# A change to a kernel

A Trainium2 kernel in raw Bass. Each change is traced through the code before it is run; then its result is given, and at the end why.

## The inputs

From the reference program:

~~~python
kernel_name = 'mk_perceiver_d1_seqx_r4_9be328'
~~~

The reference program's inputs, by name, type and shape:

~~~text
x: float32 [16, 64, 256]
ctx_1024: float32 [16, 1601, 256]
L0_xattn_Wq: float32 [256, 256]
L0_xattn_bq: float32 [256]
L0_xattn_Wk: float32 [256, 256]
L0_xattn_bk: float32 [256]
L0_xattn_Wv: float32 [256, 256]
L0_xattn_bv: float32 [256]
L0_xattn_Wo: float32 [256, 256]
L0_xattn_bo: float32 [256]
L0_attn_Wqkv: float32 [256, 768]
L0_attn_bqkv: float32 [768]
L0_attn_Wout: float32 [256, 256]
L0_attn_bout: float32 [256]
L0_ffn_wg: float32 [256, 8]
L0_ffn_W: float32 [8, 256, 256]
L0_ffn_b: float32 [8, 256]
~~~

## The kernel

This version passes the check below. Parts that the changes do not touch are left out, as marked.

~~~python
import numpy as np
import concourse.bass as bass
from concourse import mybir
from contextlib import ExitStack
P = 128
D = 256
KT = D // P
HEADS = 16
DH = D // HEADS
B = 16
SQ = 64
SK = 1601
NCH = -(-SK // P)
SKP = SK + SK % 2
LAST = SK - (NCH - 1) * P
HP = HEADS // 2
TILES = B * SQ // P
E = 8
CAP = B * SQ // E
EPS = 1e-5
VW = 66
OW = 65
NPAR = 4
NSB = 2
FRONTS, LANES = 3, 2
LAST_SLOT_FRONT = 5
SPOT_BATCH = 4
BY_SLOT = 5
SLOT_PARTS = 6
GROUPS = ((0, 3), (3, 5), (5, 6), (6, 7), (7, 8))
SLOTS = E * CAP
SEL = 72
C_ID, C_TRI, C_MASK, C_J, C_DESC, C_ROPE = 0, 128, 256, 264, 266, 274
NCONST = C_ROPE + 2 * DH
NPIECE = -(-SK // 512)
KUNITS = KT * NPIECE
VUNITS = -(-NCH // 2)
NREAL = KUNITS + VUNITS
# ... lines 39 to 45 stand in the diff
    if b == 0:
        return FIRST_ORDER
    return EVEN_ORDER if b % 2 == 0 and b < B - 2 else ODD_ORDER
KV_BASE = [sum(len(kv_order(a)) for a in range(b)) for b in range(B + 1)]
KV_AT = {(b, u): KV_BASE[b] + n for b in range(B) for n, u in enumerate(kv_order(b))}
KV_BANK = {x: (n if n < KV_BASE[1] else n - KV_BASE[1]) % (4 if n < KV_BASE[1] else 2) for x, n in KV_AT.items()}
KV_BEFORE = {x: max((n for y, n in KV_AT.items() if n < KV_AT[x] and KV_BANK[y] == KV_BANK[x]), default=-1) for x in KV_AT}
FIRST_V = next(u for u in ODD_ORDER if u >= KUNITS)
def act_frees(b, u):
    return u in (NREAL, NREAL + 2) or (b == 0 and KUNITS <= u < NREAL)
HIGHS = [x for x in KV_AT if x[1] < NREAL and not act_frees(*x)]
HIGH_AT = {x: n for n, x in enumerate(HIGHS)}
FREE_AT = {x: sum(act_frees(*y) == act_frees(*x) for y, m in KV_AT.items() if m <= n) for x, n in KV_AT.items()}
SHIFT_POS = [25, NM - 1]
PE_PROGRAM = [
    ("KKKKKKKKKKKKKmmKmmKmKmKmmKmKmKmmKmKmmmKKmmKmKmmKmKmmKKmmKmKmmsKmsmsKmsmsKmwsmswmwsKsmswmwwmKmsswmKwm"
     "wssmKsmswmwswmsmKsmsmwwsmswmwsmsKmwmsswmKmwwwswswwwswsKmmsswwmKsmswwKmssmKwwmssmwwmKmmsKmmswKmmssKwm"
     "swsmwwmswsKmsmwKmsKmsswmwmKmsswwKmwwwmKwsmKsKmswsmwwsmsKmmssKwmwsmswwmKswmwmwwssKmsmKmwswmmsKmsswwmm"
     "sKsmmswwwsKmKmsswmwmKswmmKmswKswwwmwKswKswwsmmKsmmsKmsmsKwmwwswwmsmKsKwsmKssmKswswmmKmmwwssmKswmmwKm"
     "swwswmswmwwssmKwswmmsKmmwKmKwwmwwswKsKssKsKssmwmKmwsmswwmsmKmwswwmwsmKswmsKmwssmwmKmsmKwsmsmwwwssmKm"
     "wmsswwKmssKmmKmsmwwKmmwwwwKwwsmKsKssKmswsmKmswswmmKmsKsmwwmsKKmmsKswsmmwwswsmwmsKmKmswmKswswmmwsKwms"
     "wwsmwKsmmKsmmsKmmwwwwKwswmwKsswKssmKmssmwKsmwwmssmwKswmmwswsmwKswwsmmKmmKssKmmwwsswwmwmKwmsKsmwwmssK"
     "msmKmmsKmwwmKwmswwKmwsKssKsmsmwKwmssmKswsKwmmswwwmswmKsmsKmsswwwmmswsKmwmKmKmsmKwwsmswwmKswswmmsKmss"
     "wmKmmsKmmwwKwwwsmwKsswKswsmKsmmsKsmwswwwmsmsKmKwmswmwwsmswwKmssmKmwswsmKswmwmKmmswKmsKmmsswwmwsmsKms"
     "mKmmwwwKwwswmwKsswKssmmKmwssmKswmswwmsKsmKswwmmsswwKwsmwsKwwmsmKwmssmKsmmKmwmsKwwsmsmwKwmmssKmKmmKmm"
     "wwwsKwmswKswsKwswKmmssKwssmwwwsmwswmsmKmswwsmKsmwKsmmKmKwmswmsmKmswmwsmsKwwmwmKmssmKmssmKwwmmwwssKww"
     "wmKswmKssKsmmwswsKmssmwwmwsswmKmssmKwmwwwsswmwKsKsmsmKsmKsmmKmmwwwKmsswmwwwKwsmsmKmssmKmsmKmmwwwKwww"
     "msKssKswwsKmsmsKmwsmKmwsmwsmwwwKsmmsKmwsmswwwmsmKsswmmKmswsmwKmswwmsmsKsmKsmmwKsmsKmKwwwmwwmwKmwswKs"
     "wsmwmsKsmsKssmKmwmwwsmwwsKswmmswsKmwsmswwmKswmsmwsKmmKmsswwmwsKmmswKmwmKsswmKswwswmKmwKmmKswmKssmmws"
     "wwsmsKmsmsKwmmwsswmwwmswKwsmKmsmKmswsmmKmssmwwmwsmwswmsmKmwswsmwmsKmsmwswmsZmwswwsAwswwwwssOswsAwsww"
     "ssOswswwswswsswwswssswwsHsswwsJHswwsTJAVOTSVwwwwwSPPwHwwWJVAP2PTOoWSA2HOoJPPhVTHlWVJS2AToOhSPPhlWPl2"
     "PHAocWOJAV2OHToJhSHhlTlVJcVPTPSWSPP2Wo2PPoxhWlxghcxglx2gcogFhFlFFFFcFFFFFF", 1),
]
ACT_PROGRAM = [
    ("KKgKKKKKKKKKKKKKKgKKKKKKKKKKKKRKKReKeeeeKeKeeKeeKeeeeeeKKeeeeeeKeeReeKReeeKeKeeKeeKeeKeKeeKeKeeeegeK"
     "eKeeeKeKKeeRKRKeeeeKeeKeeKeKeeeKeeeKeeKeeKeeeKKeeKReKeKRKeeeKeKeeeKeKeeKKeeeKeKeeKeeKeeeegeeKeKeRKKR"
     "KeeKeeKeKeeKeeeeKeKeeKeeeKeeKeeKeeeKKeeKKRKeRKeeKeKeeKeeKeKKeKeeKeeeeeKKeeegeKeKeeeKeKRKeRKeeeKeeeKe"
     "KeeeKeeKeeKKeeeKeKeeKeKeKeeKKeRKReKeeeKeeKeKeeeKeKeeKeeKeeKeKeegeKeeKeeKeKRKeReKeeKeeKeKeeeKeeeKeKee"
     "KeKeKeeKeKeeeKeeKRKeRKeeKeeeKeeeKeKeeKeeKeeKeeKKeeKeegeKKeeKKReKeRKeeeKKeeKeeeeeKeKeKeKeKeeeKKeeKeee"
     "KeKeeKRKReeKeeKeeKeeeeeKeeKKeeKeKeKKeeegeKeeKeKKReKeReKeeKeeKeeKeeKeeeKeeKeeKeKeeKeeeKKeeKKeKReRKeee"
     "KeKeeeKKeeeeKeeeeKeKKeeeKeeKeKeKeKKeKReeRKeeeKeeKeeKeeKeKeeeKeKeeeeeZKeeeKeReeReeeAeeeeeAeeeeeeeeeee"
     "eeHeeeHeeBATVTBVEEPPHEEVA2PTPBAH2EEPfPHViBTV2ABTEEfPPifEEPi2PAHlAV2HBTffHiTiBElVEVPTPBEEPP2EE2PPxhfi"
     "xylhfxyixl2yyfhil", 1),
]
DVE_PROGRAM = [
    ("jKKKkKBzKkzKKCKmmmmmkmKmmjmmKmKmmKmKzmmKmKmmKmKmmKKmmKmKmKmKmmKmmmKmKmmmmKmKmmmmmKmmKmmmmmKmmKvKmmKm"
     "mkmKmmKmmmmKmKmmmKmjmmKKmmKmmammKmKKmKKmmmKvmKmmmmKKmmmmKmmKmmmmKmKmKmmKmmmKmKKaKmmKmmKvmmKmKmmKmzKm"
     "KmmmmKmammkjmmKmmKmKmmKmKKKvKKmmKmmmKmmmKKmmmKmmmmKmammKmmKmKmmKmmKmKKvKKmKmmmKmmKmmKzkmmaKmmmKmmKmK"
     "mjmmKmKmmmKmmKmKKKvmKmamKmKmmmmmKKmmmKmKmmmmKmKmKmmmKmmKmKKmKKmmKmvKmKmmmKmmzmmmKmKmmKmmjKmmKmKammmK"
     "mmKmKKKmKvmKmmKmmmmKmKkmmmKmKmammKmKmmKmmKmmmmKmKKKvmmKmmKmKmmKzmmmKamKmmmKmmKmmKjmmKKmmmKmmKmKKKKvm"
     "KmmmKmmmKKmmmKmmKmmKmmmmKKmmmKmmmaKmKKmKKmmvmmKKmmmmKmKmaKmmmKmmKmKmjmmKmKmmmKmmKmKKKKvmKmamKmmmmKmm"
     "KmmKmmmKmmmKmKmmKmmmKmKmKKmKmKmKmvmKmmmKKmmmmmaKmmKmKmmmKmKmKmmmKKmmKmKmKmmKvmmKmmKmKmmmmKmmmKmmmmmm"
     "KmKmmmKmaZpvppppXDXGDNpGLpNTLppTpXDGMMUUNaMMULUWvTXDxGWdNMgMLUUnXDGTNxLadgWTnMMUxUdXgDMnMUGUWN1xL3WX"
     "DdGTNgXDLGxdngNTnMMLU1UT3MMUUWMMUUWxdgnxdqg1nqWq31qxd3gnyyyy1yyffy3fyyffyyy", 1),
]
POOL_PROGRAM = [
    ("qcvccvvfqcfvvcvcvfccppppppppppppppppppccppcpcppppcpqppppfcpppcppcppppccpcppfpcpppppppppcppppppcppcpc"
     "ppppqcpppcpppccpppppppcpppppcpcppcpppppqcppppppccppcpppppccppppppcpppcppppqcppppppppppcccpppppppppcc"
     "pcpcppppqpppppppcppcpccppppcpppcppcpppcpppppcppppppppccpcpppppppppppppppppbbpprrtZbptrbIbtbIIbrRrRbt"
     "tRrrRtrsRsIsttssRRYYRggggYg", 1),
]
def program(parts):
    return "".join(letters * times for letters, times in parts)
def max_unit(m):
    half, nth = divmod(m, 4 * FULL + 1)
    if nth < 4 * FULL:
        return [(0, 4 * half + nth // FULL, nth % FULL)]
    rest = SK - FULL * 512
    return [(j * rest, 4 * half + j, FULL) for j in range(4)]
def q_at(hp):
    return 2 * (hp % 4) + hp // 4
def front_pos(m):
    return m + (m >= SHIFT_POS[0])
FRONT = [m for m in range(MUNITS)]
FRONT.insert(SHIFT_POS[0], MUNITS)
FRONT.append(MUNITS + 1)
BATCHES = range(B)
GPS_CHUNKS, LAST_GPS = list(range(NCH)), [3, 6, 9]
GPS_LOW = [(b, k) for b in BATCHES for k in range(NCH) if k in (GPS_CHUNKS if b < B - 1 else LAST_GPS)]
DVE_LOW = [(b, k) for b in BATCHES for k in range(NCH) if (b, k) not in GPS_LOW]
GPS_COUNT = {unit: n + 1 for n, unit in enumerate(GPS_LOW)}
DVE_COUNT = {unit: n + 1 for n, unit in enumerate(DVE_LOW)}
SPLIT = 801
def piece(n):
    return n * 512, min(512, SK - n * 512)
def keys_of(k):
    return k * P, (P if k < NCH - 1 else LAST)
ONES2 = float(np.array([0x3F803F80], np.uint32).view(np.float32)[0])
def wait(eng, sem, value):
    if value > 0:
        eng.wait_ge(sem, value)
def low_quarters(u):
    n0, nn = piece(u % NPIECE) if u < KUNITS else (2 * (u - KUNITS) * P, min(2 * P, SK - 2 * (u - KUNITS) * P))
    return 2 if n0 + nn <= SPLIT else 4
def build(nc, x, ctxT, wqT, wkT, wvT, bqk, woT, wqkv, wout, brows, wg, weT, be, consts, ones2, out):
    f32, bf16 = mybir.dt.float32, mybir.dt.bfloat16
    ALU, ACT, AX = mybir.AluOpType, mybir.ActivationFunctionType, mybir.AxisListType
    ctx = ExitStack()
    with ctx:
        def sb(name, shape, dt=f32):
            return ctx.enter_context(nc.sbuf_tensor(name, shape, dt))
        def sem(name):
            return ctx.enter_context(nc.semaphore(name))
        cst = sb("cst", [P, NCONST])
        ident, tri = cst[:, C_ID:C_ID + P], cst[:, C_TRI:C_TRI + P]
        mask8, jmask = cst[:, C_MASK:C_MASK + 8], cst[:, C_J:C_J + 2]
        desc, rope = cst[:, C_DESC:C_DESC + E], cst[:, C_ROPE:C_ROPE + 2 * DH]
        ident_bf = sb("ident_bf", [P, P], bf16)
        ones_bf, tri_bf = sb("ones_bf", [P, P], bf16), sb("tri_bf", [P, P], bf16)
        half_neg = sb("half_neg", [P, TILES])
        x_all = sb("x_all", [P, TILES * D])
        att_all = sb("att_all", [P, TILES * D])
        cbuf = [sb(f"cbuf{p}", [P, KT, SK]) for p in range(2)]
        clow = [sb(f"clow{p}", [P, KT, SKP], bf16) for p in range(2)]
        khigh = sb("khigh", [P, KT, SKP], bf16)
        klow = sb("klow", [P, KT, SKP], bf16)
        kstack = [sb(f"kstack{p}", [P, HP, SKP], bf16) for p in range(2)]
        vstack = [sb(f"vstack{p}", [P, NCH, HP, VW], bf16) for p in range(2)]
        qstack = [sb(f"qstack{p}", [P, HP, P], bf16) for p in range(2)]
        prob = [sb(f"prob{p}", [P, HP * P]) for p in range(NPAR)]
        plow = [sb(f"plow{p}", [P, HP * P], bf16) for p in range(NPAR)]
        maxes = sb("maxes", [P, HP, NPIECE])
        mwords = sb("mwords", [P, 96 + 3 * HP])
        mcell = mwords[:, 96:].rearrange("p (h c) -> p h c", c=3)
        mhalves = mcell.rearrange("p h c -> p (h c)").bitcast(bf16).rearrange("p (h c) -> p h c", c=6)
        mparts = [mwords[:, 3 * hp + 1:3 * hp + 99].bitcast(bf16)[:, 1::2] for hp in range(HP)]
        oparts = sb("oparts", [P, 2, 4, 64])
        orec = sb("orec", [P, 2, 4])
        w_f = [att_all[:, n * KT * D:(n + 1) * KT * D].rearrange("p (k n) -> p k n", k=KT) for n in range(2)]
        w_hi = [sb(f"w_hi{n}", [P, KT, D], bf16) for n in range(2)]
        w_lo = [sb(f"w_lo{n}", [P, KT, D], bf16) for n in range(2)]
        bcol = sb("bcol", [P, 2, KT])
        bvcol = sb("bvcol", [P, 2, KT])
        bq4 = sb("bq4", [P, KT])
        wq_sb = sb("wq_sb", [P, KT, D])
        h0 = sb("h0", [P, D])
        h0T = sb("h0T", [P, KT, P])
        qbd = [sb(f"qbd{n}", [P, 2 * KT, P], bf16) for n in range(2)]
        q_dram = nc.dram_tensor("q_blocks", [2, B, P, KT * P], bf16, kind="Internal").ap()
        st0 = sb("st0", [P, 6])
# ... lines 186 to 217 left out
        f_T = [carve(D, keys_rooms) for _ in lanes]
        f_x, f_rows = [carve(D, keys_rooms) for _ in lanes], [carve(D, keys_rooms) for _ in lanes]
        f_high, f_low = ([carve(D // 2, keys_rooms) for _ in lanes] for _ in range(2))
        dense = range(TILES - BY_SLOT)
        b_high, b_low = ([carve(D // 2) for _ in dense] for _ in range(2))
        sc, kbd_flat = ([carve(4 * D) for _ in lanes] for _ in range(2))
        vbd = [carve(2 * HP * 2 * (DH + 1)).rearrange("p (b h j d) -> p b h j d", b=2, h=HP, j=2) for _ in fronts]
        sqT = [carve(D) for _ in lanes]
        a2, res, h2 = ([carve(D) for _ in lanes] for _ in range(3))
        y = [carve(D) for _ in dense]
# ... lines 228 to 235 left out
        b_T = [carve_late(D) for _ in lanes]
# ... lines 237 to 248 left out
        group_of = lambda t: next(g for g, (a, b) in enumerate(GROUPS) if a <= t < b)
        x2_kept = [carve_late(D) for _ in range(BY_SLOT)] + [carve_late(D, 4) for _ in dense]
        back = [kbd_flat[2][:, n * D:(n + 1) * D] for n in range(4)] + [sc[2][:, 1, n * D:(n + 1) * D] for n in range(2)]
        slot_rows = [carve_late(2 * D, 1) for _ in range(E // 2)]
        s_high, s_low = ([carve_late(D, 1).bitcast(bf16).rearrange("p (n c) -> p n c", c=P) for _ in lanes] for _ in range(2))
# ... lines 254 to 256 left out
        zeros = att_all[:, (TILES - 1) * D:TILES * D]
        x2_of = lambda t: x2_kept[t]
        def lane_tiles(name, shape):
            return [sb(f"{name}_{n}", shape) for n in lanes]
        smax, srec = (lane_tiles(n, [P, HEADS]) + [carve_late(HEADS)] for n in ("smax", "srec"))
        stats, mv, ve, rs = ({a: lane_tiles(n + a, shape) for a in "12"} for n, shape in
                             (("stats", [P, 6]), ("mv", [P, 2]), ("ve", [P, 1]), ("rs", [P, 1])))
        for rows, n in ((stats, 6), (mv, 2), (ve, 1), (rs, 1)):
            rows["1"].append(carve_late(n))
        lg, ex, eq, keep, spare_row = (carve_late(TILES * E, 3).rearrange("p (t e) -> p t e", e=E) for _ in range(5))
        wgt = carve_late(len(dense) * E, 3).rearrange("p (t e) -> p t e", e=E)
        mask = sb("mask", [P, TILES, E], bf16)
        spot = sb("spot", [P, 1 + BY_SLOT])
        slot = carve_late(TILES).bitcast(mybir.dt.int32)
        kept, total, spare, weight, lmax, lsum, first, gate = (carve_late(TILES, 3) for _ in range(8))
        by_tile = lambda rows, a, b: rows[:, a:b].unsqueeze(2).to_broadcast([P, b - a, E])
        desc_of = lambda a, b: desc.unsqueeze(1).to_broadcast([P, b - a, E])
        ps_kv = ctx.enter_context(nc.psum_tensor("ps_kv", [P, 2, 512], f32))
        ps_front = ctx.enter_context(nc.psum_tensor("ps_front", [P, 2, 512], f32))
        ps_score = ctx.enter_context(nc.psum_tensor("ps_score", [P, NSB, 512], f32))
        ps_out = ctx.enter_context(nc.psum_tensor("ps_out", [P, 2, 512], f32))
        f_bank = [[pair[:, n, :] for n in range(2)] for pair in (ps_kv, ps_front, ps_score)]
        b_bank = [[ps_out[:, n, r * D:(r + 1) * D] for r in range(2)] for n in lanes]
        ld_ones, ld_ones2, qbd_hi_rdy, q_rdy = (sem(n) for n in ("ld_ones", "ld_ones2", "qbd_hi_rdy", "q_rdy"))
        ld_x, ld_x2, ld_c, ld_wk, ld_wv, ld_wq, ld_b, ld_t, ld_o, ld_row, ld_e = (
            sem("ld_" + n) for n in ("x", "x2", "c", "wk", "wv", "wq", "b", "t", "o", "row", "e"))
        ones_set, st0_rdy, mv0_rdy, var0_rdy, rs0_rdy, bq4_rdy = (
            sem(n) for n in ("ones_set", "st0_rdy", "mv0_rdy", "var0_rdy", "rs0_rdy", "bq4_rdy"))
        fills_set = sem("fills_set")
        h0_rdy, q_sent, w_rdy, c_first, kv_free_act, v0_rdy, v0_low = (
            sem(n) for n in ("h0_rdy", "q_sent", "w_rdy", "c_first", "kv_free_act", "v0_rdy", "v0_low"))
        c_loaded = [sem("c_loaded0"), sem("c_loaded1")]
        q_loaded = sem("q_loaded")
        k_stacked = [sem(f"k_stacked{hp}") for hp in range(HP)]
        clow_done = sem("clow_done")
        wk_high, clow_dve = sem("wk_high"), sem("clow_dve")
        kv_done, kv_free, high_done = sem("kv_done"), sem("kv_free"), sem("high_done")
        m_done, m_free = sem("m_done"), sem("m_free")
        max_done, shift_ready, shift_done, shift_copied = (
            sem(n) for n in ("max_done", "shift_ready", "shift_done", "shift_copied"))
        score_done, exp_done, pv_done = sem("score_done"), sem("exp_done"), sem("pv_done")
        plow_dve, plow_gps = sem("plow_dve"), sem("plow_gps")
        out_inverse, out_read, att_done = sem("out_inverse"), sem("out_read"), sem("att_done")
        ev = {n: sem("t_" + n) for n in (
            "bvrow", "c_ps", "crow", "xb", "attT_ps", "attT", "o_ps", "x1", "stats1", "agg1", "var1", "rs1", "res",
            "h1", "h1T_ps", "h1H", "h1L", "qk_ps", "v_ps", "v", "rot", "rT_ps", "qT", "kbd", "s_ps", "smax", "sub", "exp",
            "pT_ps", "pT", "pv_ps", "srec", "att2", "att2T_ps", "att2T", "w_ps", "x2", "stats2", "agg2", "var2", "rs2",
            "h2", "h2T_ps", "h2T", "h2H", "h2L", "lg_ps", "lg", "lmax", "lsub", "ranked", "first", "mask", "lsum", "ex",
            "gate", "loc_ps", "keep", "wgt", "e_ps", "y", "slot_part", "slot", "spot",
            "sT_ps", "sH", "sL", "s_ps2", "sy", "back")}
        out_sent = sem("t_out")
        zeros_set, zeros_sent, y_sent = (sem("t_" + n) for n in ("zeros", "zeros_sent", "y_sent"))
        scattered = [sem(f"t_scattered{n}") for n in lanes]
        x_loaded = [sem(f"t_x_loaded{n}") for n in range(E // 2)]
        gathered = [sem(f"t_gathered{n}") for n in range(BY_SLOT)]
        mask_rdy = sem("t_mask4")
        ld_be, picked_rdy, pick_rdy, bias_rdy, wrot_rdy, we_rdy, vbd_set = (
            sem("t_" + n) for n in ("ld_be", "picked", "pick", "bias", "wrot", "we", "vbd"))
        locations = lambda a, b: b_bank[(b - 1) % LANES][1][:, 0:(b - a) * E].rearrange("p (t e) -> p t e", e=E)
        block = ctx.enter_context(nc.Block())
        def high(a):
            return a.bitcast(bf16)[:, 1::2]
        def kv_bank(b, u):
            return (ps_kv, ps_out)[KV_BANK[b, u] // 2][:, KV_BANK[b, u] % 2, :]
        def wait_free(eng, units):
            for frees, done in ((False, kv_free), (True, kv_free_act)):
                wait(eng, done, max((FREE_AT[x] for x in units if act_frees(*x) == frees), default=0))
        def bank_users(b, u):
            return [x for x, n in KV_AT.items() if n == KV_BEFORE[b, u]]
        def v0_stage(u):
            return prob[(u - KUNITS) // 2][:, (u - KUNITS) % 2 * 512:(u - KUNITS) % 2 * 512 + 512]
        def query_unit(t, u):
            return (0, u) if t == 0 else (2 * (t - 1), u + 2)
        def query_tile(b, u):
            return b // 2 + (u - NREAL) // 2
        def c_high(par, k, n0, n):
            return cbuf[par][:, k, :].bitcast(bf16)[:, 2 * n0 + 1:2 * (n0 + n):2]
        def p_high(slot, c0, n):
            return prob[slot][:, :].bitcast(bf16)[:, 2 * c0 + 1:2 * (c0 + n):2]
        @block.sync
        def _(sp):
            for n0, n1 in ((0, SPLIT), (SPLIT, SK)):
                sp.dma_start(cbuf[0][:, :, n0:n1], ctxT[0].rearrange("(k p) n -> p k n", p=P)[:, :, n0:n1])\
                    .then_inc(c_loaded[0] if n0 else c_first, 16)
                if n0 == 0:
# ... lines 342 to 349 stand in the diff
            def send_queries(t):
                wait_free(sp, [query_unit(t, NREAL + 1)])
# ... lines 352 to 370 stand in the diff
                    wait(sp, kv_done, KV_BASE[b + 1])
                    sp.dma_start(cbuf[par][:, :, :], ctxT[b + 2].rearrange("(k p) n -> p k n", p=P))\
                        .then_inc(c_loaded[par], 16)
            send_queries(0)
            for b in BATCHES:
                keys(b)
                if 1 <= b <= E + BY_SLOT:
                    sp.wait_ge(zeros_set, 1)
                    empty = slot_x[(b - 1) * P:b * P, :] if b <= E else slot_y[SLOTS + (b - 1 - E) * P:SLOTS + (b - E) * P, :]
                    sp.dma_start(empty, zeros).then_inc(zeros_sent, 16)
                if b == B - 2:
                    sp.wait_ge(kv_done, KV_BASE[B - 1])
                    sp.dma_start(wo_sb, woT.rearrange("(k p) n -> p k n", p=P)).then_inc(ld_o, 16)
                    sp.dma_start(wout_sb, wout.rearrange("(k p) n -> p k n", p=P)).then_inc(ld_o, 16)
                    sp.dma_start(brow[:, 0, :], brows[D:2 * D].partition_broadcast(P)).then_inc(ld_row, 16)
                    sp.dma_start(brow[:, 1, :], brows[5 * D:6 * D].partition_broadcast(P)).then_inc(ld_row, 16)
            sp.wait_ge(kv_done, KV_BASE[B])
            for k in range(KT):
                sp.dma_start(we_sb[k].rearrange("p (e n) -> p e n", e=E),
                             weT.rearrange("e (k p) n -> k p e n", p=P)[k]).then_inc(ld_e, 16)
            for n in lanes:
                sp.wait_ge(scattered[n], 16 * len(range(n, BY_SLOT, LANES)))
            for p in range(E // 2):
                sp.dma_start(slot_rows[p].rearrange("p (e d) -> p e d", e=2),
                             slot_x[pair_rows(p), :].rearrange("(e p) d -> p e d", p=P))\
                    .then_inc(x_loaded[p], 16)
            for p in range(E // 2):
                sp.wait_ge(ev["sy"], p + 1)
                sp.dma_start(slot_y[pair_rows(p), :].rearrange("(e p) d -> p e d", p=P),
                             slot_rows[p].rearrange("p (e d) -> p e d", e=2)).then_inc(y_sent, 16)
            for t in range(BY_SLOT):
                sp.wait_ge(ev["back"], t + 1)
                sp.dma_start(out[t * P:t * P + P, :], back[t]).then_inc(out_sent, 16)
            for t in range(BY_SLOT, TILES):
                sp.wait_ge(ev["y"], E * (t - BY_SLOT + 1))
                sp.dma_start(out[t * P:t * P + P, :], y[t - BY_SLOT]).then_inc(out_sent, 16)
            sp.wait_ge(out_sent, 16 * TILES)
        @block.gpsimd
        def _(pool):
            nc.gpsimd.memset(ones_bf[:, :], 1.0).then_inc(ones_set, 1)
            nc.gpsimd.memset(bias3[:, :], 0.0).then_inc(ones_set, 1)
            nc.gpsimd.memset(half_neg[:, :], -0.5).then_inc(ones_set, 1)
            nc.gpsimd.memset(zeros, 0.0).then_inc(zeros_set, 1)
            pool.wait_ge(ones_set, 3)
            def query_norm(t):
                pool.wait_ge(var0_rdy, t + 1)
                nc.gpsimd.tensor_tensor(rs0[:, :], ve0[:, :], half_neg[:, 0:1], ALU.pow).then_inc(rs0_rdy, 1)
                pool.wait_ge(rs0_rdy, t + 1)
                if t:
                    pool.wait_ge(kv_done, KV_AT[query_unit(t - 1, NREAL)] + 1)
                nc.gpsimd.tensor_scalar(h0[:, :], x_all[:, t * D:(t + 1) * D], mv0[:, 0:1], rs0[:, :],
                                        ALU.subtract, ALU.mult).then_inc(h0_rdy, 1)
            query_norm(0)
            def low_context(b, quarter):
                par, k, (a, n) = b % 2, quarter % 2, ((0, SPLIT), (SPLIT, SK - SPLIT))[quarter // 2]
                if quarter == 0 and b >= 2:
                    pool.wait_ge(kv_done, KV_BASE[b - 1])
                if b == 0 and quarter < 2:
                    pool.wait_ge(c_first, 16)
                else:
                    pool.wait_ge(c_loaded[par], 16 * (b // 2 + 1))
                nc.gpsimd.tensor_tensor(clow[par][:, k, a:a + n], cbuf[par][:, k, a:a + n], c_high(par, k, a, n),
                                        ALU.subtract).then_inc(clow_done, 1)
            for quarter in range(3):
                low_context(0, quarter)
            for r in range(3):
                pool.dma_start(bias3[32 * r:32 * r + E, 2 * D:3 * D], be).then_inc(ld_be, 16)
                pool.dma_start(bias3[32 * r:32 * r + 1, 0:2 * D],
                               brows[2 * D:4 * D].rearrange("(p n) -> p n", p=1)).then_inc(ld_be, 16)
            pool.dma_start(bvcol[:, 0, :], brows[0:D].rearrange("(k p) -> p k", p=P),
                           allow_slow_non_contiguous=True).then_inc(ld_be, 16)
            pool.dma_start(bvcol[:, 1, :], brows[4 * D:5 * D].rearrange("(k p) -> p k", p=P),
                           allow_slow_non_contiguous=True).then_inc(ld_be, 16)
            pool.dma_start(wqkv_sb[:, :, :], wqkv.rearrange("(k p) n -> p k n", p=P)).then_inc(ld_t, 16)
            pool.dma_start(wg_sb[:, :, :], wg.rearrange("(k p) n -> p k n", p=P)).then_inc(ld_t, 16)
            def rotated(dst, src):
                nc.gpsimd.tensor_tensor(dst[..., 0:8], src[..., 0:8], src[..., 1:DH:2], ALU.subtract).then_inc(wrot_rdy, 1)
                nc.gpsimd.tensor_tensor(dst[..., 8:DH], src[..., 8:DH], src[..., 0:DH:2], ALU.add).then_inc(wrot_rdy, 1)
            def fold(n, contexts_done, values_done, chunks_done, norms_done):
                pool.wait_ge(clow_done, contexts_done)
# ... lines 451 to 477 left out
            def low_prob(b, k):
                _, n = keys_of(k)
# ... lines 480 to 506 left out
                        pool.wait_ge(vbd_set, FRONTS + 2 * n + j + 1)
            def first_constant(t):
                pool.wait_ge(ev["crow"], 1)
                x_rows = x_all[:, t * D:(t + 1) * D]
                nc.gpsimd.tensor_tensor(x_rows, x_rows, crow[:, 0, :], ALU.add).then_inc(ev["xb"], 1)
            def second_constant(t):
                n = t % FRONTS
                pool.wait_ge(ev["crow"], 2)
                pool.wait_ge(ev["x1"], t + 1)
                if t == 0:
                    pool.wait_ge(score_done, 2 * NCH * (B - 1))
                    pool.wait_ge(pv_done, NCH * (B - 1))
                wait(pool, ev["x2"], t + 1 - FRONTS)
                nc.gpsimd.tensor_tensor(res[n], f_x[n], crow[:, 1, :], ALU.add).then_inc(ev["res"], 1)
            def inverse_root(t, a):
                n = lane(t, a)
                pool.wait_ge(ev["var" + a], t + 1)
                nc.gpsimd.tensor_tensor(rs[a][n][:, :], ve[a][n][:, :], half_neg[:, 0:1], ALU.pow).then_inc(ev["rs" + a], 1)
            def low_rows(t):
                n = t % LANES
                pool.wait_ge(ev["h2T"], t + 1)
                pool.wait_ge(ev["h2H"], t - BY_SLOT + 1)
                d = t - BY_SLOT
                nc.gpsimd.tensor_tensor(flat3(b_low[d]), flat3(b_T[n]), flat3(b_high[d]), ALU.subtract).then_inc(ev["h2L"], 1)
            def rows_to_slots(t):
                if t == 0:
                    pool.wait_ge(zeros_sent, 16 * (E + BY_SLOT))
                pool.wait_ge(ev["h2"], t + 1)
                pool.wait_ge(ev["slot"], group_of(t) + 1)
                pool.indirect_dma_start(slot_x, bass.IndirectOffsetOnAxis(ap=slot[:, t:t + 1], axis=0), h2_kept[t], None)\
                    .then_inc(scattered[t % LANES], 16)
            def rows_back(t):
                if t == 0:
                    pool.wait_ge(zeros_sent, 16 * (E + BY_SLOT))
                    pool.wait_ge(y_sent, 16 * (E // 2))
                pool.indirect_dma_start(back[t], None, slot_y, bass.IndirectOffsetOnAxis(ap=slot[:, t:t + 1], axis=0))\
                    .then_inc(gathered[t], 16)
            def low_experts(quarter):
                k, a = quarter // 2, quarter % 2 * 4 * D
                pool.wait_ge(ld_e, 32)
                w = we_sb[k][:, a:a + 4 * D]
                nc.gpsimd.tensor_tensor(we_low[k][:, a:a + 4 * D], w, high(w), ALU.subtract).then_inc(we_rdy, 1)
            contexts = iter([(b, quarter) for b in BATCHES[1:] for quarter in range(4)])
            chunks, folds, roots = iter(GPS_LOW), iter(range(3 + KT)), iter(range(1, TILES))
            contexts_done, values_done, chunks_done, norms_done, values = 3, 0, 0, 1, iter(range(KUNITS, NREAL))
            tiles = {kind: iter(range(TILES)) for kind in "btrRI"}
            tiles.update(Y=iter(range(BY_SLOT, TILES)), s=iter(range(BY_SLOT)), g=iter(range(BY_SLOT)))
            for letter in program(POOL_PROGRAM):
                if letter == "c":
                    low_context(*next(contexts))
                    contexts_done += 1
                if letter == "f":
                    fold(next(folds), contexts_done, values_done, chunks_done, norms_done)
                if letter == "v":
                    first_values_low(next(values))
                    values_done += 1
                if letter == "q":
                    query_norm(next(roots))
                    norms_done += 1
                if letter == "p":
                    chunks_done += 1
                if letter == "p":
                    low_prob(*next(chunks))
                if letter == "Z":
                    rooms_empty()
                if letter == "b":
                    first_constant(next(tiles["b"]))
                if letter == "t":
                    second_constant(next(tiles["t"]))
                if letter == "r":
                    inverse_root(next(tiles["r"]), "1")
                if letter == "R":
                    inverse_root(next(tiles["R"]), "2")
                if letter == "Y":
                    low_rows(next(tiles["Y"]))
                if letter == "I":
                    low_experts(next(tiles["I"]))
                if letter == "s":
                    rows_to_slots(next(tiles["s"]))
                if letter == "g":
# ... lines 587 to 592 stand in the diff
                if t == 0:
                    pe.wait_ge(ld_c, 16)
                wait_free(pe, bank_users(b, u))
                for k in range(KT):
                    mm = nc.tensor.transpose(kv_bank(b, u)[:, k * P:(k + 1) * P], h0[:, k * P:(k + 1) * P], ident)
# ... lines 598 to 603 stand in the diff
                    for k in range(KT):
                        mm = nc.tensor.matmul(kv_bank(b, u)[:, 0:2 * KT * SQ]
                                              .rearrange("p (b o q) -> p b o q", b=2, o=KT)[:, :, o, :],
                                              wq_sb[:, k, o * P:(o + 1) * P],
                                              h0T[:, k, :].rearrange("p (b q) -> p b q", b=2),
                                              start=(k == 0), stop=(k == KT - 1), skip_group_check=True)
                mm.then_inc(kv_done, 1)
            def project(b, u):
                par = b % 2
                if b == 0:
                    pe.wait_ge(c_first, 16)
                if b or low_quarters(u) == 4:
                    pe.wait_ge(c_loaded[par], 16 * (b // 2 + 1))
                if low_quarters(u) == 2:
                    pe.wait_ge(clow_done, 4 * b - (b > 0) + 2)
                else:
                    pe.wait_ge(clow_done, 4 * b + 3)
                    pe.wait_ge(clow_dve, 1)
                if b == 0:
                    pe.wait_ge(w_rdy, 1 if u < KUNITS else 3)
                wait_free(pe, bank_users(b, u))
                ps = kv_bank(b, u)
                if u < KUNITS:
                    t, n = divmod(u, NPIECE)
                    n0, nn = piece(n)
                    terms = [(w, c, k) for k in range(KT) for w, c in ((w_hi, 0), (w_hi, 1), (w_lo, 0))]
                    for j, (w, c, k) in enumerate(terms):
                        rhs = clow[par][:, k, n0:n0 + nn] if c else c_high(par, k, n0, nn)
                        mm = nc.tensor.matmul(ps[:, 0:nn], w[0][:, k, t * P:(t + 1) * P], rhs,
                                              start=(j == 0), stop=(j == len(terms) - 1))
                else:
                    c0 = 2 * (u - KUNITS)
                    for a, c in enumerate(range(c0, min(c0 + 2, NCH))):
                        n0, nn = keys_of(c)
                        terms = [(w, hi, k) for k in range(KT) for w, hi in ((w_hi, 1), (w_lo, 1), (w_hi, 0))]
                        for j, (w, hi, k) in enumerate(terms):
                            lhs = c_high(par, k, n0, nn) if hi else clow[par][:, k, n0:n0 + nn]
                            mm = nc.tensor.matmul(ps[0:nn, a * D:(a + 1) * D], lhs, w[1][:, k, :],
                                                  start=(j == 0), stop=(j == len(terms) - 1))
                mm.then_inc(kv_done, 1)
            def bank_free(b, pos):
                b, pos = (b, pos - 2) if pos >= 2 else (b - 1, pos - 2 + NM)
                if pos in SHIFT_POS:
                    wait(pe, shift_copied, 2 * b + SHIFT_POS.index(pos) + 1)
                else:
                    wait(pe, m_free, MUNITS * b + pos - (pos > SHIFT_POS[0]) + 1)
            def max_scores(b, m):
                par = b % 2
                ps = ps_front[:, front_pos(m) % 2, :]
                bank_free(b, front_pos(m))
                if m == 0:
                    pe.wait_ge(q_loaded, 48 * (b + 1))
                for at, hp, n in max_unit(m):
                    n0, nn = piece(n)
                    if n == 0:
                        pe.wait_ge(k_stacked[hp], 48 * (b + 1))
                    mm = nc.tensor.matmul(ps[:, at:at + nn], qstack[par][0:96, q_at(hp), :],
                                          kstack[par][0:96, hp, n0:n0 + nn], start=True, stop=True)
                mm.then_inc(m_done, 1)
            def shift_rows(b, half):
                pe.wait_ge(shift_ready, 2 * b + half + 1)
                bank_free(b, SHIFT_POS[half])
                for j in range(4):
                    mm = nc.tensor.matmul(ps_front[0:98, SHIFT_POS[half] % 2, j * P:(j + 1) * P],
                                          mparts[4 * half + j], ident_bf[:, :], start=True, stop=True)
                mm.then_inc(shift_done, 1)
            def score_half(b, h):
                k, e = divmod(h, 2)
                n0, nn = keys_of(k)
                par = b % 2
                wait(pe, exp_done, 2 * NCH * b + h - NSB + 1)
                if k == 0:
                    pe.wait_ge(shift_copied, 2 * b + e + 1)
                if h == 0 and b == 0:
                    pe.wait_ge(fills_set, 3)
                    pe.wait_ge(ld_ones, 16)
                if h == 0 and b == 1:
                    pe.wait_ge(ld_ones2, 16)
                for j in range(4):
                    hp = 4 * e + j
                    mm = nc.tensor.matmul(ps_score[0:nn, h % NSB, j * P:(j + 1) * P],
                                          kstack[par][0:98, hp, n0:n0 + nn], qstack[par][0:98, q_at(hp), :],
                                          start=True, stop=True)
                mm.then_inc(score_done, 1)
            def weigh(b, k, half):
                par = b % 2
                n0, nn = keys_of(k)
                slot = (NCH * b + k) % NPAR
                if half == 0:
# ... lines 693 to 696 left out
                    if k == 0:
                        if b == 0:
                            wait_free(pe, [(0, u) for u in FIRST_ORDER])
                            pe.wait_ge(v0_low, VUNITS)
                        wait(pe, out_read, b)
                for part in range(2):
                    for hp in range(4 * half, 4 * half + 4):
                        o = ps_out[:, half, (hp % 4) * OW:(hp % 4 + 1) * OW]
                        lhs = plow[slot][0:nn, hp * P:(hp + 1) * P] if part else p_high(slot, hp * P, P)[0:nn]
                        mm = nc.tensor.matmul(o[:, 32 * part:OW], lhs, vstack[par][0:nn, k, hp, 32 * part:OW],
# ... lines 707 to 719 left out
            def product3(dst, rows_high, rows_low, w_high, w_low, biases=()):
                terms = [(rows, w, k) for k in range(KT)
                         for rows, w in ((rows_high, w_high), (rows_high, w_low), (rows_low, w_high))]
                for i, (rows, w, k) in enumerate(terms):
                    mm = nc.tensor.matmul(dst, rows[:, k, :], w(k), start=(i == 0), stop=(i == len(terms) - 1 and not biases),
                                          skip_group_check=True)
                for i, (cols, row, bias) in enumerate(biases):
# ... lines 727 to 729 left out
            def constants():
# ... lines 731 to 734 left out
                for a, w in enumerate((wo_sb, wout_sb)):
# ... lines 736 to 804 left out
            def self_columns(t):
# ... lines 806 to 810 left out
                for g, (a, b) in enumerate(GROUPS):
# ... lines 812 to 830 left out
            def counts(g):
                a, b = GROUPS[g]
                pe.wait_ge(ones_set, 3)
                pe.wait_ge(ev["mask"], g + 1)
                nc.tensor.matmul(locations(a, b), tri_bf[:, :], mask[:, a:b, :], start=True, stop=(b == 1), skip_group_check=True)
                for t in range(a, b):
                    for s in range(t):
                        mm = nc.tensor.matmul(locations(a, b)[:, t - a, :], ones_bf[:, :], mask[:, s, :], start=False,
# ... lines 839 to 877 left out
            tiles = {kind: iter(range(TILES)) for kind in "AOHJVTSW2ohl"}
            groups = iter(range(len(GROUPS)))
            halves = iter([(t, r) for t in range(TILES) for r in range(2)])
            pairs = iter([(t, pair) for t in range(BY_SLOT, TILES) for pair in range(E // 2)])
            columns, products = iter(range(E // 2)), iter(range(E // 2))
            for letter in program(PE_PROGRAM):
                if letter == "x":
                    slot_columns(next(columns))
                if letter == "g":
                    slot_experts(next(products))
# ... lines 888 to 938 left out
        def _(act):
            act.dma_start(x_all[:, 0:D], x[0:P, :]).then_inc(ld_x, 16)
# ... lines 941 to 956 left out
            def query_high(t):
                act.wait_ge(q_rdy, t + 1)
                wait(act, q_sent, 32 * t)
# ... lines 960 to 965 left out
            def high_part(b, u):
                par = b % 2
# ... lines 968 to 978 left out
                else:
# ... lines 980 to 984 left out
                    nc.scalar.copy(vstack[par][0:rows, c0:c0 + nch, :, 32:64],
                                   kv_bank(b, u)[0:rows, 0:nch * D].rearrange("p (c h d) -> p c h d", c=nch, h=HP))\
                        .then_inc(high_done, 1)
            def exponentials(b, h):
                k, e = divmod(h, 2)
                _, nn = keys_of(k)
# ... lines 991 to 997 left out
                nc.scalar.activation(prob[slot][0:nn, e * 512:e * 512 + 512], ps_score[0:nn, h % NSB, :], ACT.Exp)\
                    .then_inc(exp_done, 1)
            def copy_shift(b, half):
                act.wait_ge(shift_done, 2 * b + half + 1)
                nc.scalar.copy(qstack[b % 2][96:98, half::2, :],
# ... lines 1003 to 1060 left out
            query_tiles = iter(range(TILES))
            tiles = {kind: iter(range(TILES)) for kind in "AHVTB2fi"}
            groups = iter(range(len(GROUPS)))
            tiles.update(h=iter(range(BY_SLOT, TILES)), x=iter(range(E // 2)), y=iter(range(E // 2)))
            exps, copies = (iter([(t, r) for t in range(TILES) for r in range(2)]) for _ in range(2))
# ... lines 1066 to 1118 left out
        def _(dve):
# ... lines 1120 to 1122 left out
            def query_moments(t):
                if t < 2:
                    dve.wait_ge(ld_x2 if t else ld_x, 16)
                wait(dve, mv0_rdy, t)
                nc.vector.bn_stats(st0[:, :], x_all[:, t * D:(t + 1) * D]).then_inc(st0_rdy, 1)
# ... lines 1128 to 1161 left out
            def query_low(t):
# ... lines 1163 to 1165 left out
                wait(dve, q_sent, 32 * t)
# ... lines 1167 to 1188 left out
            def low_prob(b, k):
                _, nn = keys_of(k)
# ... lines 1191 to 1196 left out
            def low_part(b, u):
                par = b % 2
# ... lines 1199 to 1207 left out
                else:
# ... lines 1209 to 1211 left out
                    v = vstack[par][0:rows, c0:c0 + nch, :, :]
# ... lines 1213 to 1215 left out
            def maximum(b, m):
# ... lines 1217 to 1219 left out
                _, hp, n = unit[0]
                _, nn = piece(n)
# ... lines 1222 to 1259 left out
            def first_sum(t):
# ... lines 1261 to 1264 left out
                nc.vector.tensor_tensor(f_x[n], f_bank[n][1][:, 0:D], x_all[:, t * D:(t + 1) * D], ALU.add)\
# ... lines 1266 to 1393 left out
            queries = {kind: iter(range(kind != "j", TILES)) for kind in "kzj"}
            maxima = iter([(b, m) for b in BATCHES for m in range(MUNITS)])
            chunks, quotients, rows_of = iter(DVE_LOW), iter(BATCHES), iter(BATCHES)
            tiles = {kind: iter(range(TILES)) for kind in "XDGNLTWxdgn"}
            routed, weighed = iter(range(len(GROUPS))), iter(range(len(GROUPS)))
            tops, parts = (iter([(t, r) for t in range(TILES) for r in range(2)]) for _ in range(2))
            pairs = iter([(t, pair) for t in range(BY_SLOT, TILES) for pair in range(E // 2)])
# ... lines 1401 to 1438 left out
                    t = next(tiles["D"])
# ... lines 1440 to 1515 left out
~~~

## The check

Each version is built for the chip and then run in the instruction-level simulator with its race detector on. The run must end, and the outputs must be finite and agree with the reference within bounds. A version can fail by a data race, a semaphore race, a deadlock, NaN or inf, wrong values, a read of memory that it has not written, or a refusal by the build. The simulator fills memory that was never written with NaN and refuses most reads of bytes that still belong to an earlier tile. The race detector takes semaphore waits and drains, with what follows from them, as order. Queue order serves between TensorE's matmuls and transposes, except in the row-tile case below; on another engine it does not order a compute instruction's write after an earlier compute instruction's read, whatever the distance. It also counts as data races, when nothing orders them, two engines on one PSUM bank and 32-partition quadrant, reads included; two matmuls from different row tiles of one tiling mode into one bank and quadrant; and two Pool instructions in which different Q7 cores both read or both write the same 16 partitions, the cores being counted from each operand's start partition. A wait on an engine's compute instruction covers its earlier compute instructions. Most reads of SBUF or PSUM bytes last written under another tensor's name are refused, padding included.

## Change 1, to the kernel above

~~~diff
--- before.py
+++ after.py
@@ -39,7 +39,7 @@
 FULL = SK // 512
 MUNITS = 2 * (4 * FULL + 1)
 NM = MUNITS + 2
-FIRST_ORDER = [15, 16, 0, 1, 2, 3, 4, 5, 17, 6, 8, 9, 10, 11, 12, 7, 13, 18, 14]
+FIRST_ORDER = [15, 16, 0, 1, 2, 3, 4, 5, 6, 8, 9, 10, 17, 11, 12, 7, 13, 18, 14]
 EVEN_ORDER = [0, 1, 2, 3, 4, 5, 6, 8, 9, 17, 7, 10, 11, 12, 13, 18, 14]
 ODD_ORDER = [0, 1, 2, 3, 4, 5, 6, 8, 9, 7, 10, 11, 12, 13, 14]
 def kv_order(b):
@@ -342,8 +342,6 @@
                     sp.dma_start(w_f[0][:, :, :], wkT.rearrange("(k p) n -> p k n", p=P)).then_inc(ld_wk, 16)
                 else:
                     sp.dma_start(w_f[1][:, :, :], wvT.rearrange("(k p) n -> p k n", p=P)).then_inc(ld_wv, 16)
-            sp.dma_start(x_all[:, D:TILES * D].rearrange("p (t d) -> p t d", t=TILES - 1),
-                         x.rearrange("(t p) d -> p t d", p=P)[:, 1:TILES, :]).then_inc(ld_x2, 16)
             sp.dma_start(cbuf[1][:, :, :], ctxT[1].rearrange("(k p) n -> p k n", p=P)).then_inc(c_loaded[1], 16)
             sp.dma_start(kstack[0][96:98, :, :].rearrange("p a n -> p (a n)").bitcast(f32), ones2).then_inc(ld_ones, 16)
             sp.dma_start(kstack[1][96:98, :, :].rearrange("p a n -> p (a n)").bitcast(f32), ones2).then_inc(ld_ones2, 16)
@@ -352,19 +350,27 @@
                 for n in range(2):
                     sp.dma_start(q_dram[n, 2 * t:2 * t + 2].rearrange("b p n -> p b n"),
                                  qbd[n][:, :, :].rearrange("p (b o) c -> p b (o c)", o=KT)).then_inc(q_sent, 16)
+            def load_queries(b):
+                sp.wait_ge(q_sent, 32 * (b // 2 + 1))
+                for g, n in enumerate((0, 0, 1)):
+                    sp.dma_start(qstack[b % 2][32 * g:32 * g + 32, :, :].rearrange("p (r o) c -> p r (o c)", o=KT),
+                                 q_dram[n, b].rearrange("(r p) n -> p r n", p=32)).then_inc(q_loaded, 16)
             def keys(b):
                 par = b % 2
                 wait(sp, score_done, 2 * NCH * (b - 1))
-                sp.wait_ge(q_sent, 32 * (b // 2 + 1))
-                for g, n in enumerate((0, 0, 1)):
-                    sp.dma_start(qstack[par][32 * g:32 * g + 32, :, :].rearrange("p (r o) c -> p r (o c)", o=KT),
-                                 q_dram[n, b].rearrange("(r p) n -> p r n", p=32)).then_inc(q_loaded, 16)
+                if b:
+                    load_queries(b)
                 for t in range(KT):
                     wait_free(sp, [(b, u) for u in range(NPIECE * t, NPIECE * (t + 1))])
                     for r in range(4):
                         for g, src in enumerate((khigh, klow, khigh)):
                             sp.dma_start(kstack[par][32 * g:32 * g + 32, 4 * t + r, 0:SK],
                                          src[32 * r:32 * r + 32, t, 0:SK]).then_inc(k_stacked[4 * t + r], 16)
+                        if b == 0 and t == 0 and r == 0:
+                            load_queries(0)
+                    if b == 0 and t == 0:
+                        sp.dma_start(x_all[:, D:TILES * D].rearrange("p (t d) -> p t d", t=TILES - 1),
+                                     x.rearrange("(t p) d -> p t d", p=P)[:, 1:TILES, :]).then_inc(ld_x2, 16)
                 if b % 2 == 0 and b < B - 2:
                     send_queries(b // 2 + 1)
                 if b + 2 < B:
@@ -587,6 +593,11 @@
                     rows_back(next(tiles["g"]))
         @block.tensor
         def _(pe):
+            def warm(products):
+                for _ in range(products):
+                    nc.tensor.matmul(ps_score[:, 0, 0:P], ones_bf[:, :], ones_bf[:, :], start=True, stop=True)
+            pe.wait_ge(ones_set, 1)
+            warm(40)
             def norm_columns0(b, u):
                 t = query_tile(b, u)
                 pe.wait_ge(h0_rdy, t + 1)
@@ -598,6 +609,7 @@
                 mm.then_inc(kv_done, 1)
             def query(b, u):
                 if query_tile(b, u) == 0:
+                    warm(12)
                     pe.wait_ge(ld_wq, 16)
                 wait_free(pe, [(b, u - 1)] + bank_users(b, u))
                 for o in range(KT):
~~~

### Trace

1. Hunks in order.
 - `FIRST_ORDER`: unit 17 (`NREAL + 2`, columns of query tile 1) moves from position 8 to 12. `KV_AT`, `KV_BANK`, `KV_BEFORE` and `FREE_AT` follow.
 - Sync prologue: the `x_all[:, D:]` load (`ld_x2`) leaves its place before `cbuf[1]`.
 - `load_queries` is split out of `keys`. For b == 0 it runs after the first three `kstack` pieces, and the `ld_x2` load follows the t == 0 pieces.
 - Tensor prologue: `warm`, 40 matmuls into `ps_score[:, 0, 0:P]` after `ones_set` 1.
 - `query`, tile 0: `warm(12)` before `ld_wq`.
 - The four engine program strings do not change.

2. Constants. SK = 1601 gives NPIECE = 4, KUNITS = 8, NCH = 13, VUNITS = 7, NREAL = 15. New batch 0 positions are 15:0, 16:1, 0:2, 1:3, 2:4, 3:5, 4:6, 5:7, 6:8, 8:9, 9:10, 10:11, 17:12, 11:13, 12:14, 7:15, 13:16, 18:17, 14:18. There are still 19 entries, each unit once, so `KV_BASE` stays. Banks are position mod 4: unit 17 stays in bank 0, and its previous user becomes unit 6 (position 8). Units 6, 8, 9 and 10 move one bank. `wait_free(pe, bank_users(...))` derives its waits from the same tables, so the tensor side follows the shift.

3. Does the free counting still match? `act_frees` holds for 15, 17 and batch 0's value units. Units counted on `kv_free` run 16, 0, 1, 2, 3, 4, 5, 6, 7, 18 in both orders, so 17's move leaves that count alone. `FREE_AT` is 1 for unit 16, then 2, 3, 4, 5 for units 0, 1, 2, 3. On `kv_free_act` the order becomes 15, 8, 9, 10, 17, and so on. The scalar engine's dispatch lines are left out, so whether it consumes 17 in that order is not visible.

4. `warm`: is the operand written? `memset(ones_bf[:, :], 1.0).then_inc(ones_set, 1)` is Pool's first increment, and the later two come from the same engine, so value 1 or more covers `ones_bf`. bf16 inputs with fp32 PSUM output, 128 columns in one bank, `start=True`: legal. Are the bytes wanted by anyone? `score_half` overwrites `ps_score` with `start=True` on the same TensorE, whose matmuls complete in program order according to the Trainium skill's TensorE page. Exponentials read only after `score_done`. The warm-up is harmless.

5. `load_queries`: `keys(b)` for b >= 1 keeps its `score_done` wait and then loads, as before. For b = 0 the buffer is fresh, and `q_sent` 32 follows from `send_queries(0)`, issued earlier on the same queue. Three increments of 16 per batch still give `q_loaded` 48(b + 1). The count closes.

6. The moved `ld_x2` load. Who reads `x_all[:, D:]` first? Vector's `query_moments(t)`: `dve.wait_ge(ld_x2 if t else ld_x, 16)` for t < 2. Tile 1 therefore waits for this load, so no unwritten read follows. The open question is whether the load can be issued before Vector stops there.

7. Issue condition. In `keys(0)` at t = 0, sync runs `wait_free(sp, [(b, u) for u in range(NPIECE * t, NPIECE * (t + 1))])`, which covers units 0 to 3. None is freed by the scalar engine, so it needs `kv_free` 5. Only after that wait and the `kstack` pieces does the `x_all` transfer go out. Previously it had no such wait in front of it.

8. Vector's order. The program starts `jKKKkKBzKkzKKCKmmmmm`. Whole-string counts are 8 `j`, 7 `k`, 7 `z`, and `queries` starts `k` and `z` at tile 1 and `j` at tile 0. The dispatch is left out, so the letters are matched from counts and dependencies. There are eight `K` before the first `m`, and batch 0 has exactly eight entries in `HIGHS`: key units 0 to 7. Does that fit the tensor program? It begins with 13 `K`, `mm`, `K`, `mm`. With 15 and 16 issued ahead of the string, the 13 cover positions 2 to 14, and the next `K` is position 15, unit 7, before a third `m` needs a freed bank. It fits. If 15 and 16 were inside the string, unit 7 would come after the third `m`, while Vector's first `m` waits behind unit 7; the passing kernel would stop. So the first three Vector `K` are units 0, 1, 2.

9. Which letter is `query_moments(1)`? Unit 17 precedes the first score unit, and its `h0_rdy` 2 comes from Pool's first `q`, which needs `var0_rdy` 2 and hence tile 1's moments. The second `j` stands after several `m`, too late, and fits unit 18. Between `k` and `z`, every tile has `k` first, and statistics must precede the aggregation and variance. The column copy out of unit 17 belongs to the scalar engine through `act_frees`, so nothing else for tile 1 would come before its moments. Hence `k` is `query_moments`, and its first use stands after three `K`.

10. Run it. After `j` and `KKK`, `kv_free` is 4 (units 16, 0, 1, 2). Vector stops at `k` on `ld_x2` >= 16. Unit 3's `low_part` is the next `K`, behind this wait on the same in-order queue. Sync needs `kv_free` 5 before it may issue the `x_all` load. Each waits for the other. Could the scalar engine supply the fifth count? Its frees go to the separate `kv_free_act`, and `act_frees(0, 3)` is false. No other printed instruction issues the `ld_x2` transfer.

11. Correction to the weight of step 3: the order of 17 on the scalar engine matters less, since Vector and sync are stuck whatever it does. The tensor engine would run on until a bank of unit 3, or `h0_rdy` 2, stops it.

12. Weighing: warm-up, query loading and bank tables close. The moved load forms a cycle, sync on `kv_free` 5 and Vector on `ld_x2`, independent of timing. The one inferred link is the meaning of `k`; if `z` held the moments, unit 3 would already be free and the run could go on. The forecast is a deadlock in batch 0.

Verdict before the run: it deadlocks (chance of passing: 17 in 100).

### Result

The version deadlocked.

~~~text
DeadlockException: Deadlock detected!
simulate(): machine quiescent with 18 timeline(s) still parked — deadlock:
  Core 0: DVE waits for SP, SP waits for DVE.
  Core 0: DVE is stuck at I-14753 (EventSemaphore, just before kernel.py:1139): ld_x2 (Sem105) is 0 and must be >= 16. SP I-79 (DMACopy, kernel.py:372) would add 16, but comes 15 instructions after I-63, where SP is stuck.
  Core 0: SP is stuck at I-63 (DMACopy, kernel.py:367): kv_free (Sem144) is 3 and must be >= 5. DVE I-14756 (TensorScalarPtr, kernel.py:1218) would add 1, but comes 2 instructions after I-14753, where DVE is stuck; 237 more instructions would add to it.
  Core 0: PE is stuck at I-1822 (Matmult, kernel.py:644): kv_free (Sem144) is 3 and must be >= 4. DVE I-14756 (TensorS
~~~

## Trying a fix

Steps 6 to 10 found this cycle: DVE, parked on `ld_x2` (0, must be 16) before tile 1's `bn_stats`; SP, parked on `kv_free` (3, must be 5) before the `kstack` copies. The fourth free, which PE awaits, is also behind DVE. The load must precede that wait.

~~~diff
--- before.py
+++ after.py
@@ -369,7 +369,4 @@
                         if b == 0 and t == 0 and r == 0:
                             load_queries(0)
-                    if b == 0 and t == 0:
-                        sp.dma_start(x_all[:, D:TILES * D].rearrange("p (t d) -> p t d", t=TILES - 1),
-                                     x.rearrange("(t p) d -> p t d", p=P)[:, 1:TILES, :]).then_inc(ld_x2, 16)
                 if b % 2 == 0 and b < B - 2:
                     send_queries(b // 2 + 1)
@@ -379,4 +376,6 @@
                         .then_inc(c_loaded[par], 16)
             send_queries(0)
+            sp.dma_start(x_all[:, D:TILES * D].rearrange("p (t d) -> p t d", t=TILES - 1),
+                         x.rearrange("(t p) d -> p t d", p=P)[:, 1:TILES, :]).then_inc(ld_x2, 16)
             for b in BATCHES:
                 keys(b)
~~~

Before the moved load, sync now waits only for what `send_queries(0)` needs, `kv_free` 1, and the run reached 3 without `ld_x2`. The load still follows `cbuf[1]`, both ones rows and the query blocks. Its count and destination stay. The remaining risk is the new place of unit 17: the left-out dispatch of the scalar and vector engines may hold a wait or an order that no longer fits `FIRST_ORDER`. Tables printed here follow it, so passing is likely. Chance of passing: 85 in 100.

The patched version passed the check.

The run confirms that the cycle is gone once the load precedes the key wait, and that the new `FIRST_ORDER` fits the left-out dispatch in the check; the patched version was not run on a chip. The patch cures the fault and adds no wait. It gives up placing the load behind `load_queries(0)` and the t == 0 pieces. Moving `k` behind more `K` in `DVE_PROGRAM` is another place to mend.

## Why change 1 failed

The rule comes from the code and the message: a wait blocks every later instruction on its queue, so a load may not stand behind counts that its own consumer's engine gives only after the load. Before the change no wait stood ahead of the `x_all` load in sync's prologue. A chip would hang too: the Trainium skill's page on hangs lists unsatisfiable semaphore waits as a cause.

The trace in hindsight. Steps 7 and 9 decided it: the load behind `kv_free` 5, and `k` as the moments. The cycle of step 10 is the one reported, though its count is wrong.

Step 8, "the first three Vector `K` are units 0, 1, 2", is false: `kv_free` stopped at 3, likely units 16, 0, 1. "Vector's first `m` waits behind unit 7" falls with it: the eighth `K` is then likely unit 6. So does the argument that 15 and 16 must be issued ahead of the tensor string, which rested on that wait.

Step 10, "`kv_free` is 4 (units 16, 0, 1, 2)", is false: it is 3. "Unit 3's `low_part` is the next `K`" fails with it: likely unit 2.

Step 11, "until a bank of unit 3, or `h0_rdy` 2, stops it", is false: PE needs `kv_free` 4, the bank of unit 2.

Step 12, "if `z` held the moments, unit 3 would already be free", is false: one `K` stands between the first `k` and the first `z`, which takes `kv_free` from 3 only to 4. Nor was `k` the one inferred link, since the units of the `K` were inferred too.

Steps 8 and 9 inferred the letters from counts, the dispatch being left out; the stuck `ld_x2` wait settles `k`. The patched version keeps `FIRST_ORDER`, `warm` and `load_queries` as the change wrote them, which settles those for the checker only.

To carry over. When a load is moved behind a semaphore wait on its issuing queue, find the load's first consumer and count how many increments of that semaphore the consumer's engine issues before it stops for the load. Together with what other engines give without the load, they must reach the count of the wait.
